# A change to a kernel

A Trainium2 kernel in Tile for eight cores. Each change is traced through the code before it is run; then its result is given, and at the end why.

## The inputs

From the reference program:

~~~python
kernel_name = 'mk_prb_d1_jaxref_r4_b65854'
~~~

The reference program's inputs, by name, type and shape, before any split over the cores:

~~~text
L0_attn_x: bfloat16 [2, 2048, 512]
L0_attn_in_proj_w: bfloat16 [2048, 512]
L0_attn_conv_w: bfloat16 [1024, 4]
L0_attn_conv_b: bfloat16 [1024]
L0_attn_x_proj_w: bfloat16 [1296, 1024]
L0_attn_dt_proj_w: bfloat16 [16, 16]
L0_attn_dt_proj_b: bfloat16 [16]
L0_attn_A_log: bfloat16 [16]
L0_attn_D: bfloat16 [16]
L0_attn_out_proj_w: bfloat16 [512, 1024]
L0_ffn_w1: bfloat16 [1408, 512]
L0_ffn_w2: bfloat16 [1408, 512]
L0_ffn_w3: bfloat16 [512, 1408]
~~~

## The kernel

This version passes the check below.

~~~python
import numpy as np
import ml_dtypes
from concourse import mybir
import concourse.bass as bass
BF = mybir.dt.bfloat16
F32 = mybir.dt.float32
AF = mybir.ActivationFunctionType
OP = mybir.AluOpType
PS = bass.MemoryType.PSUM
AX = mybir.AxisListType
def input_shard_spec():
    eight = (("core_a", "core_b", "hbm"), None)
    return {
        "L0_attn_in_proj_w": eight,
        "L0_ffn_w1": eight,
        "L0_ffn_w2": eight,
        "L0_ffn_w3": eight,
        "L0_attn_out_proj_w": eight,
    }
def _consts():
    bf = ml_dtypes.bfloat16
    k = np.arange(128)
    tri = (k[:, None] <= k[None, :]).astype(np.float32)
    cbf = np.concatenate([np.eye(128, dtype=np.float32), tri], axis=1).astype(bf)
    col = np.arange(2048) // 128
    r = np.arange(64)
    ind = np.where(((r % 32)[:, None] == col[None, :]) & (r % 32 < 16)[:, None], -1.0, 0.0).astype(bf)
    lsel = np.zeros((8, 512), np.float32)
    for e in range(2):
        for c in range(4):
            lsel[e * 4 + c, c * 128:(c + 1) * 128] = 1.0
    pc = np.zeros((8, 8), np.float32)
    for rank in range(8):
        q = rank % 4
        pc[rank, 0] = 1.0 if q > 0 else 0.0
        for j in range(3):
            pc[rank, 1 + j] = 0.0 if j < q else -30000.0
        pc[rank, 4] = 1.0 if q > 1 else 0.0
        pc[rank, 5] = 1.0 if q > 2 else 0.0
    return tri, cbf, ind, lsel.astype(bf), pc
def kernel(tc, ins, outs):
    nc = tc.nc
    out = outs[0].rearrange("b s d -> (b s) d")
    x = ins["L0_attn_x"].rearrange("b s d -> (b s) d")
    win, wxp = ins["L0_attn_in_proj_w"], ins["L0_attn_x_proj_w"]
    tri_d, cbf_d, ind_d, lsel_d, pc_d = (nc.inline_tensor(a, name=n) for a, n in zip(
        _consts(), ("k_tri", "k_cbf", "k_ind", "k_lsel", "k_pc")))
    stg = nc.dram_tensor("stg", [8, 128, 1056], BF)
    cst_d = nc.dram_tensor("cst_d", [2, 16, 512], BF)
    V, A, G, T, S = nc.vector, nc.scalar, nc.gpsimd, nc.tensor, nc.sync
    def heads(ap, n=8):
        return ap.rearrange("p (h q) -> p h q", h=n)
    def over(ap, n=8):
        return ap.unsqueeze(2).to_broadcast([128, n, 64])
    with (
        tc.tile_pool(name="P", bufs=1) as P,
        tc.tile_pool(name="W", bufs=2) as W,
        tc.tile_pool(name="mm", bufs=5, space=PS) as MM,
        tc.tile_pool(name="sm", bufs=3, space=PS) as SM,
    ):
        e_win = [P.tile([128, 8, 512], BF, name=f"e_win{i}", tag=f"t_win{i}") for i in range(2)]
        e_wx = P.tile([128, 8, 1024], BF, name="e_wx", tag="t_wx")
        e_wbc = P.tile([128, 8, 256], BF, name="e_wbc", tag="t_m3")
        e_w12 = P.tile([128, 8, 1408], BF, name="e_w12")
        e_w3o = P.tile([128, 8, 1216], BF, name="e_w3o")
        e_gam = P.tile([128, 8, 4], F32, name="e_gam")
        outg = nc.dram_tensor("outg", [4, 8, 128, 512], BF)
        shared = [e_win[0][:], e_win[1][:], e_wx[:], e_wbc[:], e_w12[:], e_w3o[:], e_gam[:], stg[:], outg[:]]
        with (
            tc.collective(replica_groups=[list(range(8))], shared_outs=shared, sems=12) as cc,
            tc.manual_schedule(engines={mybir.EngineType.PE, mybir.EngineType.Activation, mybir.EngineType.DVE,
                                        mybir.EngineType.Pool}),
        ):
            sems = list(cc.sems)
            def bcast(dst, src, acq=None, pat="R p f -> S p R f"):
                s = sems.pop(0)
                inc = cc.remote_dma_broadcast_einops(dst, src, remote_sem=s, repeat=pat)
                cc.wait_inc(s, inc, acquire=[dst if acq is None else acq])
            A.preload_act_table_set("natural_log_exp_and_others")
            pid = S.partition_id()
            natw = P.tile([128, 2, 512], BF, name="natw", tag="t_xd0")
            cbf = P.tile([128, 256], BF, name="cbf")
            ident, trib = cbf[:, 0:128], cbf[:, 128:256]
            A.dma_start(out=cbf[:], in_=cbf_d[:, :])
            A.dma_start(out=natw[:], in_=win.rearrange("(i p) d -> p i d", p=128))
            nat12 = P.tile([88, 4, 512], BF, name="nat12", tag="t_m0")
            nat3 = P.tile([64, 1408], BF, name="nat3")
            nato = P.tile([64, 1024], BF, name="nato")
            xt = P.tile([128, 5, 512], BF, name="xt")
            V.memset(xt[:, 4, :], 0.0)
            xr = x[bass.ds(pid * 512, 512), :].rearrange("(t p) d -> p t d", p=128)
            pcb = P.tile([128, 8], F32, name="pcb")
            cwr = P.tile([8, 5, 128], BF, name="cwr")
            natx = P.tile([128, 1024], BF, name="natx", tag="t_f0")
            natbc = P.tile([32, 1024], BF, name="natbc", tag="t_f2")
            wdt = P.tile([16, 1024], BF, name="wdt")
            dtwT = P.tile([16, 16], BF, name="dtwT")
            rows = P.tile([128, 48], BF, name="rows")
            S.dma_start(out=xt[0:3, 4, :], in_=x[bass.ds((pid * 512 + 4093) % 4096, 3), :])
            S.dma_start(out=xt[:, 0:2, :], in_=xr[:, 0:2])
            S.dma_start(out=xt[:, 2:4, :], in_=xr[:, 2:4])
            S.dma_start(out=cwr[:, 0:4, :].rearrange("m a b -> m (a b)"),
                        in_=ins["L0_attn_conv_w"].rearrange("(m p) k -> m (p k)", p=128))
            S.dma_start(out=cwr[:, 4, :], in_=ins["L0_attn_conv_b"][:].rearrange("(m p) -> m p", p=128))
            S.dma_start(out=pcb[:], in_=pc_d[bass.ds(pid, 1), :].to_broadcast([128, 8]))
            A.dma_start(out=nat12[:, 0:2, :], in_=ins["L0_ffn_w1"].rearrange("(b p) d -> p b d", p=88))
            A.dma_start(out=nat12[:, 2:4, :], in_=ins["L0_ffn_w2"].rearrange("(b p) d -> p b d", p=88))
            def late_loads(gate):
                A.copy(nat3[0:1, 0:1], gate)
                S.dma_start(out=nat3[:], in_=ins["L0_ffn_w3"][:, :])
                S.dma_start(out=natbc[:], in_=wxp[bass.ds(pid * 32 + 1040, 32), :])
                S.dma_start(out=natx[:], in_=wxp[bass.ds(pid * 128, 128), :])
                with nc.allow_non_contiguous_dma(reason="small weights"):
                    S.dma_start(out=wdt[:], in_=wxp[1024:1040, :])
                    S.dma_start(out=dtwT[:], in_=ins["L0_attn_dt_proj_w"].rearrange("h r -> r h"))
                for i, nm in enumerate(("L0_attn_dt_proj_b", "L0_attn_A_log", "L0_attn_D")):
                    S.dma_start(out=rows[:, i * 16:(i + 1) * 16], in_=ins[nm][:].partition_broadcast(128))
                S.dma_start(out=nato[:], in_=ins["L0_attn_out_proj_w"][:, :])
                S.dma_start(out=tri[:], in_=tri_d[:, :])
                S.dma_start(out=rx[0:64, :], in_=ind_d[:, :])
                S.dma_start(out=lx[64:72, :], in_=lsel_d[:, :])
            tri = P.tile([128, 128], F32, name="tri")
            ones = P.tile([128, 128], F32, name="ones")
            V.memset(ones[:], 1.0)
            rx = P.tile([72, 2048], BF, name="rx")
            lx = P.tile([72, 512], BF, name="lx")
            V.memset(lx[:], 0.0)
            gs = P.tile([128, 4], F32, name="gs")
            V.memset(gs[:], 0.0)
            junk = P.tile([88, 1408], BF, name="junk", tag="t_xd2")
            for i in range(2):
                pt = SM.tile([128, 512], BF, name="pt", tag="s")
                for kt in range(4):
                    T.transpose(pt[:, kt * 128:(kt + 1) * 128], natw[:, i, kt * 128:(kt + 1) * 128], ident)
                mw = P.tile([128, 512], BF, name=f"mw{i}")
                A.copy(mw[:], pt[:])
                if i == 0:
                    late_loads(mw[0:1, 0:1])
                bcast(e_win[i][:], mw[:])
            pcw = SM.tile([128, 5, 8], BF, name="pcw", tag="s")
            for k in range(5):
                src = cwr[:, 0:4, :].rearrange("m a b -> m (a b)").rearrange("m (p k) -> m k p", k=4)[:, k] if k < 4 \
                    else cwr[:, 4, :]
                T.transpose(pcw[:, k, :], src, ident[0:8, 0:8])
            cw = P.tile([128, 5, 8], F32, name="cw")
            st = P.tile([128, 5, 6], F32, name="st")
            mv = P.tile([128, 5, 2], F32, name="mv")
            rstd = P.tile([128, 5], F32, name="rstd")
            xn = P.tile([128, 5, 512], BF, name="xn", tag="t_m2")
            xT = P.tile([128, 4, 512], BF, name="xT")
            xTh = P.tile([128, 4, 4], BF, name="xTh")
            def xnorm(t):
                V.tensor_scalar(xn[:, t, :], xt[:, t, :], mv[:, t, 0:1], rstd[:, t:t + 1], OP.subtract, OP.mult)
            def xtrans(hf):
                pt = SM.tile([128, 4, 256], BF, name="pt", tag="s")
                for t in range(2):
                    for kt in range(4):
                        T.transpose(pt[:, kt, t * 128:(t + 1) * 128],
                                    xn[:, hf * 2 + t, kt * 128:(kt + 1) * 128], ident)
                return pt
            def gpart(i):
                if i < 2:
                    A.activation(junk[:, 0:1024].rearrange("p (a b) -> p a b", a=2), nat12[:, 2 * i:2 * i + 2, :],
                                 AF.Abs, accum_out=gs[0:88, i:i + 1])
                else:
                    A.activation(junk[0:64, :], nat3[:], AF.Abs, accum_out=gs[0:64, 2:3])
            V.bn_stats(out=st[:, 4, :], in_=xt[:, 4, :])
            for t in range(4):
                V.bn_stats(out=st[:, t, :], in_=xt[:, t, :])
            for t in range(5):
                V.bn_aggr(out=mv[:, t, :], in_=st[:, t, :])
            V.tensor_scalar(rstd[:], mv[:, :, 1], 1e-5, None, OP.add)
            gpart(0)
            A.activation(rstd[:], rstd[:], AF.Ln)
            A.activation(rstd[:], rstd[:], AF.Exp, scale=-0.5)
            gpart(1)
            A.preload_act_table_set("silu_and_others")
            V.tensor_copy(cw[:], pcw[:])
            xnorm(0)
            xnorm(1)
            p0 = xtrans(0)
            xnorm(2)
            xnorm(3)
            V.tensor_copy(xT[:, :, 0:256], p0[:])
            p1 = xtrans(1)
            V.tensor_copy(xT[:, :, 256:512], p1[:])
            V.tensor_scalar(rstd[:, 4:5], rstd[:, 4:5], pcb[:, 0:1], None, OP.mult)
            xnorm(4)
            pt = SM.tile([128, 4, 4], BF, name="pt", tag="s")
            for kt in range(4):
                T.transpose(pt[:, kt, :], xn[0:4, 4, kt * 128:(kt + 1) * 128], ident[0:4, 0:4])
            V.tensor_copy(xTh[:], pt[:])
            rowf = P.tile([128, 48], F32, name="rowf")
            def wi(z, m, kt):
                return e_win[m % 2][:, z * 4 + m // 2, kt * 128:(kt + 1) * 128]
            xb = P.tile([128, 8, 520], BF, name="xb", tag="t_m1")
            xbr = P.tile([128, 8, 512], BF, name="xbr", tag="t_xbr")
            sz = P.tile([128, 8, 512], BF, name="sz")
            dtW = P.tile([128, 8, 16], BF, name="dtW")
            mwx = P.tile([128, 8, 128], BF, name="mwx", tag="t_f1")
            mwbc = P.tile([128, 32, 8], BF, name="mwbc")
            conv = []
            def halo(par):
                ph = SM.tile([128, 4, 4], F32, name="ph", tag="s")
                for i in range(4):
                    for kt in range(4):
                        T.matmul(ph[:, i, :], lhsT=wi(0, 2 * i + par, kt), rhs=xTh[:, kt, :], start=kt == 0, stop=kt == 3)
                V.tensor_copy(xb[:, par:8:2, 1:4], ph[:, :, 0:3])
            def in_x(m):
                pm = MM.tile([128, 512], F32, name="pm", tag="m")
                for kt in range(4):
                    T.matmul(pm[:], lhsT=wi(0, m, kt), rhs=xT[:, kt, :], start=kt == 0, stop=kt == 3)
                A.copy(xb[:, m, 4:516], pm[:])
                if m < 2:
                    halo(m)
                t3 = W.tile([128, 512], BF, name="t3", tag="b1k", bufs=8)
                G.tensor_scalar(t3[:], xb[:, m, 4:516], cw[:, 3, m:m + 1], cw[:, 4, m:m + 1], OP.mult, OP.add)
                tk = []
                for k in range(3):
                    t_ = W.tile([128, 512], BF, name=f"t{k}", tag="b1k", bufs=8)
                    V.tensor_scalar(t_[:], xb[:, m, 1 + k:513 + k], cw[:, k, m:m + 1], None, OP.mult)
                    tk.append(t_)
                V.tensor_tensor(tk[0][:], tk[0][:], tk[1][:], OP.add)
                V.tensor_tensor(tk[2][:], tk[2][:], t3[:], OP.add)
                V.tensor_tensor(tk[0][:], tk[0][:], tk[2][:], OP.add)
                conv.append((m, tk[0]))
            def silu_x():
                m, t_ = conv.pop(0)
                A.activation(xbr[:, m, :], t_[:], AF.Silu)
            def in_z(m):
                pm = MM.tile([128, 512], F32, name="pm", tag="m")
                for kt in range(4):
                    T.matmul(pm[:], lhsT=wi(1, m, kt), rhs=xT[:, kt, :], start=kt == 0, stop=kt == 3)
                A.activation(sz[:, m, :], pm[:], AF.Silu)
            in_x(0)
            in_x(2)
            silu_x()
            in_x(4)
            silu_x()
            in_x(6)
            silu_x()
            pt = SM.tile([128, 8, 32], BF, name="pt", tag="s")
            for kt in range(8):
                T.transpose(pt[:, kt, :], natbc[:, kt * 128:(kt + 1) * 128], ident[0:32, 0:32])
            A.copy(mwbc[:].rearrange("p i k -> p k i"), pt[:])
            bcast(e_wbc[:], mwbc[:].rearrange("p a b -> p (a b)"))
            in_x(1)
            silu_x()
            pt = SM.tile([128, 8, 128], BF, name="pt", tag="s")
            for kt in range(8):
                T.transpose(pt[:, kt, :], natx[:, kt * 128:(kt + 1) * 128], ident)
            A.copy(mwx[:], pt[:])
            bcast(e_wx[:], mwx[:].rearrange("p a b -> p (a b)"))
            in_x(3)
            silu_x()
            in_x(5)
            silu_x()
            in_x(7)
            silu_x()
            in_z(0)
            gpart(2)
            bcast(e_gam[:], gs[:])
            in_z(2)
            silu_x()
            in_z(4)
            in_z(6)
            in_z(1)
            pw = SM.tile([128, 8, 16], F32, name="pw", tag="s")
            for kt in range(8):
                T.matmul(pw[:, kt, :], lhsT=wdt[:, kt * 128:(kt + 1) * 128], rhs=dtwT[:], start=True, stop=True)
            V.tensor_copy(dtW[:], pw[:])
            V.tensor_copy(rowf[:], rows[:])
            in_z(3)
            in_z(5)
            in_z(7)
            gsum = P.tile([128, 4], F32, name="gsum")
            thr = P.tile([128, 4], F32, name="thr")
            nthr = P.tile([128, 4], F32, name="nthr")
            qt = P.tile([88, 3456], BF, name="qt", tag="t_win1")
            q12 = qt[:, 0:2048].rearrange("p (a b) -> p a b", a=4)
            q3 = qt[0:64, 2048:3456]
            Drow = P.tile([128, 1024], BF, name="Drow")
            def quant():
                V.tensor_reduce(gsum[:], e_gam[:].rearrange("p r k -> p k r"), AX.X, OP.add)
                pg = SM.tile([128, 4], F32, name="pg", tag="s")
                T.matmul(pg[:], lhsT=ones[:], rhs=gsum[:], start=True, stop=True)
                V.tensor_scalar(thr[:], pg[:], 1.0 / 720896.0, 1e-8, OP.mult, OP.add)
                V.tensor_scalar(nthr[:], thr[:], -0.5, None, OP.mult)
                V.tensor_scalar(thr[:], thr[:], 0.5, None, OP.mult)
                for i in range(2):
                    G.tensor_scalar(q12[:, 2 * i:2 * i + 2, :], nat12[:, 2 * i:2 * i + 2, :], thr[0:88, i:i + 1], None,
                                    OP.is_gt)
                G.tensor_copy(heads(Drow[:], 16), over(rowf[:, 32:48], 16))
                G.tensor_scalar(q3, nat3[:], thr[0:64, 2:3], None, OP.is_gt)
            def quant12():
                for i in range(2):
                    V.scalar_tensor_tensor(q12[:, 2 * i:2 * i + 2, :], nat12[:, 2 * i:2 * i + 2, :], nthr[0:88, i:i + 1],
                                           q12[:, 2 * i:2 * i + 2, :], OP.is_lt, OP.subtract)
                mw12 = P.tile([128, 16, 4, 2, 11], BF, name="mw12", tag="t_m3")
                for hf in range(2):
                    pt = SM.tile([128, 2, 352], BF, name="pt", tag="s")
                    for k in range(2):
                        kt = hf * 2 + k
                        for a in range(4):
                            T.transpose(pt[:, k, a * 88:(a + 1) * 88], q12[:, a, kt * 128:(kt + 1) * 128],
                                        ident[0:88, 0:88])
                        V.tensor_scalar(mw12[:, :, kt].rearrange("p i w j -> p w i j"),
                                        pt[:, k, :].rearrange("p (w i j) -> p w i j", w=2, i=16), -1.0, None, OP.mult)
                bcast(e_w12[:], mw12[:].rearrange("p a b c d -> p (a b c d)"))
            def quant3():
                V.scalar_tensor_tensor(q3, nat3[:], nthr[0:64, 2:3], q3, OP.is_lt, OP.subtract)
                mw3o = P.tile([128, 19, 64], BF, name="mw3o", tag="t_m1")
                q3v = q3.rearrange("p (h j) -> p j h", j=11)
                pt = SM.tile([128, 8, 64], BF, name="pt", tag="s")
                for j in range(8):
                    T.transpose(pt[:, j, :], nato[:, j * 128:(j + 1) * 128], ident[0:64, 0:64])
                A.copy(mw3o[:, 11:19, :], pt[:])
                pt = SM.tile([128, 11, 64], BF, name="pt", tag="s")
                for j in range(11):
                    T.transpose(pt[:, j, :], q3v[:, j], ident[0:64, 0:64])
                V.tensor_scalar(mw3o[:, 0:11, :], pt[:], -0.5, None, OP.mult)
                bcast(e_w3o[:], mw3o[:].rearrange("p a b -> p (a b)"))
            wxv = e_wx[:].rearrange("p r (k c) -> p r k c", k=8)
            wbcv = e_wbc[:].rearrange("p r (i k) -> p (r i) k", k=8)
            kord = (0, 2, 4, 6, 1, 3, 5, 7)
            pd = SM.tile([128, 4, 16], F32, name="pd", tag="s")
            for t in range(4):
                for kt in kord:
                    T.matmul(pd[:, t, :], lhsT=xbr[:, kt, t * 128:(t + 1) * 128], rhs=dtW[:, kt, :],
                             start=kt == 0, stop=kt == 7)
            v = P.tile([128, 4, 16], F32, name="v")
            V.tensor_tensor(v[:], pd[:], rowf[:, 0:16].unsqueeze(1).to_broadcast([128, 4, 16]), OP.add)
            av = P.tile([128, 4, 16], F32, name="av")
            nA = P.tile([128, 16], F32, name="nA")
            A.preload_act_table_set("natural_log_exp_and_others")
            A.activation(nA[:], rowf[:, 16:32], AF.Exp)
            A.activation(av[:], v[:], AF.Abs)
            A.activation(av[:], av[:], AF.Exp, scale=-1.0)
            A.activation(av[:], av[:], AF.Ln, bias=1.0)
            dt = P.tile([128, 4, 16], F32, name="dt")
            V.scalar_tensor_tensor(dt[:], v[:], 0.0, av[:], OP.max, OP.add)
            a_ = P.tile([128, 4, 16], F32, name="a_")
            V.scalar_tensor_tensor(a_[:], dt[:], -1.0, nA[:].unsqueeze(1).to_broadcast([128, 4, 16]), OP.mult, OP.mult)
            bc = []
            for i in range(2):
                pm = MM.tile([128, 512], F32, name="pm", tag="m")
                for kt in kord:
                    T.matmul(pm[:], lhsT=wbcv[:, i * 128:(i + 1) * 128, kt], rhs=xbr[:, kt, :],
                             start=kt == 0, stop=kt == 7)
                t_ = P.tile([128, 512], BF, name=f"bc{i}")
                A.copy(t_[:], pm[:])
                bc.append(t_)
            BT, CT = bc
            Xdt, Xw, DX, F, M = [], [], [], [None], []
            def x_proj(t):
                xd = P.tile([128, 1024], BF, name=f"xd{t}", tag=f"t_xd{t}")
                xw = P.tile([128, 1024], BF, name=f"xw{t}", tag=f"t_xw{t}")
                dx = P.tile([128, 1024], BF, name=f"dx{t}")
                for g in range(2):
                    gs_ = slice(g * 512, (g + 1) * 512)
                    pm = MM.tile([128, 512], F32, name="pm", tag="m")
                    for kt in range(8):
                        T.matmul(pm[:], lhsT=xbr[:, kt, t * 128:(t + 1) * 128], rhs=wxv[:, 4 * g:4 * g + 4, kt, :],
                                 start=kt == 0, stop=kt == 7)
                    xp = W.tile([128, 512], BF, name="xp", tag="b1k", bufs=8)
                    A.copy(xp[:], pm[:])
                    hs = slice(t * 16 + 8 * g, t * 16 + 8 * g + 8)
                    V.tensor_tensor(heads(xw[:, gs_]), heads(pm[:]), over(wdt_[:, hs]), OP.mult)
                    V.tensor_tensor(heads(xd[:, gs_]), heads(pm[:]), over(dt[:, t, 8 * g:8 * g + 8]), OP.mult)
                    G.tensor_tensor(dx[:, gs_], xp[:], Drow[:, gs_], OP.mult)
                Xdt.append(xd)
                Xw.append(xw)
                DX.append(dx)
            def state(c):
                dst = msg[:, 0:1024] if c == 3 else P.tile([128, 1024], BF, name=f"F{c + 1}", tag=f"t_f{c}")[:]
                for g in range(2):
                    gs_ = slice(g * 512, (g + 1) * 512)
                    pm = MM.tile([128, 512], F32, name="pm", tag="m")
                    T.matmul(pm[:], lhsT=Btok[:, c, :], rhs=Xw[c][:, gs_], start=True, stop=True)
                    if c == 0:
                        A.copy(dst[:, gs_], pm[:])
                    else:
                        tmp = W.tile([128, 512], F32, name="ftmp", tag="f2k", bufs=6)
                        G.tensor_tensor(heads(tmp[:]), heads(F[c][:, gs_]), over(dch[:, c, 8 * g:8 * g + 8]), OP.mult)
                        V.tensor_tensor(dst[:, gs_], tmp[:], pm[:], OP.add)
                F.append(dst)
            def scores(i):
                c, g = divmod(i, 4)
                if g == 0:
                    M.append(P.tile([128, 2048], BF, name=f"M{c}", tag=f"t_m{(0, 2, 3, 1)[c]}"))
                gs_ = slice(g * 512, (g + 1) * 512)
                pm = MM.tile([128, 512], F32, name="pm", tag="m")
                T.matmul(pm[:], lhsT=lx[:, c * 128:(c + 1) * 128], rhs=rx[:, gs_], start=True, stop=True)
                r_ = W.tile([128, 512], F32, name="r_", tag="f2k", bufs=6)
                A.activation(r_[:], pm[:], AF.Relu, scale=-1.0)
                l_ = W.tile([128, 512], BF, name="l_", tag="b1k", bufs=8)
                A.activation(l_[:], r_[:], AF.Exp, scale=-1.0)
                V.tensor_tensor(heads(M[c][:, gs_], 4), heads(l_[:], 4),
                                Gm[:, c, :].unsqueeze(1).to_broadcast([128, 4, 128]), OP.mult)
            hid = P.tile([128, 11, 512], BF, name="hid", tag="t_wx")
            w12v = e_w12[:].rearrange("p r (i k w j) -> p (r i) k w j", k=4, w=2, j=11)
            def ffn(j):
                p1 = MM.tile([128, 512], F32, name="pm", tag="m")
                p2 = MM.tile([128, 512], F32, name="pm", tag="m")
                for w_, p_ in ((0, p1), (1, p2)):
                    for kt in range(4):
                        T.matmul(p_[:], lhsT=w12v[:, :, kt, w_, j], rhs=xT[:, kt, :], start=kt == 0, stop=kt == 3)
                th = W.tile([128, 512], BF, name="th", tag="b1k", bufs=8)
                A.activation(th[:], p1[:], AF.Tanh, scale=0.5)
                V.scalar_tensor_tensor(hid[:, j, :], th[:], 1.0, p2[:], OP.add, OP.mult)
            quant()
            pcs = SM.tile([128, 2, 64], F32, name="pcs", tag="s")
            af = a_[:].rearrange("p c h -> p (c h)")
            T.matmul(pcs[:, 0, :], lhsT=tri[:], rhs=af, start=True, stop=True)
            T.matmul(pcs[:, 1, :], lhsT=ones[:], rhs=af, start=True, stop=True)
            pct = SM.tile([16, 512], F32, name="pct", tag="s")
            for c in range(4):
                T.matmul(pct[:, c * 128:(c + 1) * 128], lhsT=a_[:, c, :], rhs=tri[:], start=True, stop=True)
            cs = P.tile([128, 2, 64], F32, name="cs")
            V.tensor_copy(cs[:], pcs[:])
            V.tensor_copy(lx[0:16, :], pct[:])
            V.tensor_tensor(lx[32:48, :], pct[:], lx[0:16, :], OP.subtract)
            S.dma_start(out=cst_d[0], in_=lx[0:16, :])
            S.dma_start(out=cst_d[1], in_=lx[32:48, :])
            for e in range(2):
                S.dma_start(out=rx[64 + 4 * e:68 + 4 * e, :].rearrange("c (h l) -> c h l", h=16),
                            in_=cst_d[e].rearrange("h (c l) -> c h l", c=4))
            wdec = P.tile([128, 64], F32, name="wdec")
            V.tensor_tensor(wdec[:], cs[:, 1, :], cs[:, 0, :], OP.subtract)
            A.activation(wdec[:], wdec[:], AF.Exp)
            wdt_ = P.tile([128, 64], F32, name="wdt_")
            V.tensor_tensor(wdt_[:], wdec[:], dt[:].rearrange("p c h -> p (c h)"), OP.mult)
            dch = P.tile([128, 4, 16], F32, name="dch")
            A.activation(dch[:].rearrange("p c h -> p (c h)"), cs[:, 1, :], AF.Exp)
            ecs = P.tile([128, 64], F32, name="ecs")
            A.activation(ecs[:], cs[:, 0, :], AF.Exp)
            msg = P.tile([128, 1056], BF, name="msg")
            V.tensor_reduce(msg[:, 1024:1056].bitcast(F32), cs[:, 1, :].rearrange("p (c h) -> p h c", c=4), AX.X, OP.add)
            pch = P.tile([128, 4, 16], F32, name="pch")
            V.tensor_copy(pch[:, 1, :], cs[:, 1, 0:16])
            for c in range(2, 4):
                V.tensor_tensor(pch[:, c, :], pch[:, c - 1, :], cs[:, 1, (c - 1) * 16:c * 16], OP.add)
            A.activation(pch[:, 1:4, :], pch[:, 1:4, :], AF.Exp)
            Btok = P.tile([128, 4, 128], BF, name="Btok")
            pt = SM.tile([128, 4, 128], BF, name="pt", tag="s")
            for c in range(4):
                T.transpose(pt[:, c, :], BT[:, c * 128:(c + 1) * 128], ident)
            A.copy(Btok[:], pt[:])
            Gm = P.tile([128, 4, 128], BF, name="Gm")
            x_proj(0)
            pgm = SM.tile([128, 4, 128], F32, name="pgm", tag="s")
            for c in range(4):
                cs_ = slice(c * 128, (c + 1) * 128)
                T.matmul(pgm[:, c, :], lhsT=BT[:, cs_], rhs=CT[:, cs_], start=True, stop=True)
            V.tensor_tensor(Gm[:], pgm[:], trib.unsqueeze(1).to_broadcast([128, 4, 128]), OP.mult)
            quant12()
            x_proj(1)
            state(0)
            quant3()
            scores(0)
            scores(1)
            x_proj(2)
            state(1)
            for i in range(2, 5):
                scores(i)
            x_proj(3)
            state(2)
            for i in range(5, 7):
                scores(i)
            ffn(0)
            state(3)
            bcast(stg[:], msg[:], pat="R p f -> S R p f")
            for j in range(1, 6):
                ffn(j)
                scores(6 + j)
            sin = P.tile([128, 3, 1056], BF, name="sin")
            S.dma_start(out=sin[:], in_=stg[bass.ds((pid // 4) * 4, 3), :, :].rearrange("r p f -> p r f"))
            Tj = [sin[:, j, 1024:1056].bitcast(F32) for j in range(3)]
            ew = P.tile([128, 3, 16], F32, name="ew")
            V.tensor_scalar(ew[:, 0, :], Tj[1], pcb[:, 4:5], pcb[:, 1:2], OP.mult, OP.add)
            V.scalar_tensor_tensor(ew[:, 0, :], Tj[2], pcb[:, 5:6], ew[:, 0, :], OP.mult, OP.add)
            V.tensor_scalar(ew[:, 1, :], Tj[2], pcb[:, 5:6], pcb[:, 2:3], OP.mult, OP.add)
            V.tensor_scalar(ew[:, 2, :], Tj[2], 0.0, pcb[:, 3:4], OP.mult, OP.add)
            A.activation(ew[:], ew[:], AF.Exp)
            Sc = [P.tile([128, 1024], BF, name=f"S{c}", tag=f"t_xw{c}") for c in range(4)]
            def carry0(g):
                gs_ = slice(g * 512, (g + 1) * 512)
                tj = []
                for j in range(3):
                    t_ = W.tile([128, 512], F32, name="t0", tag="f2k", bufs=6)
                    (G if j == 1 else V).tensor_tensor(heads(t_[:]), heads(sin[:, j, gs_]),
                                                       over(ew[:, j, 8 * g:8 * g + 8]), OP.mult)
                    tj.append(t_)
                V.tensor_tensor(tj[0][:], tj[0][:], tj[2][:], OP.add)
                V.tensor_tensor(Sc[0][:, gs_], tj[0][:], tj[1][:], OP.add)
            def carry(c, g):
                gs_ = slice(g * 512, (g + 1) * 512)
                E = V if g == 0 else G
                t_ = W.tile([128, 512], F32, name="t0", tag="f2k", bufs=6)
                E.tensor_tensor(heads(t_[:]), heads(Sc[0][:, gs_]), over(pch[:, c, 8 * g:8 * g + 8]), OP.mult)
                E.tensor_tensor(Sc[c][:, gs_], t_[:], F[c][:, gs_], OP.add)
            Yg = P.tile([128, 8, 512], BF, name="Yg", tag="t_xbr")
            w3v = e_w3o[:].rearrange("p r (j i) -> p j r i", j=19)
            outv = out.rearrange("(r t p) d -> t r p d", t=4, p=128)
            YX = []
            YXall = P.tile([128, 4, 1024], BF, name="yx", tag="t_win0")
            def y_off(c):
                yx = YXall[:, c, :]
                for g in range(2):
                    gs_ = slice(g * 512, (g + 1) * 512)
                    po = MM.tile([128, 512], F32, name="pm", tag="m")
                    T.matmul(po[:], lhsT=CT[:, c * 128:(c + 1) * 128], rhs=Sc[c][:, gs_], start=True, stop=True)
                    yt = W.tile([128, 512], BF, name="yt", tag="b1k", bufs=8)
                    V.tensor_tensor(heads(yt[:]), heads(po[:]), over(ecs[:, c * 16 + 8 * g:c * 16 + 8 * g + 8]), OP.mult)
                    G.tensor_tensor(yx[:, gs_], yt[:], DX[c][:, gs_], OP.add)
                YX.append(yx)
            def y_all(c):
                cs_ = slice(c * 128, (c + 1) * 128)
                for hf in range(2):
                    py = MM.tile([128, 4, 128], F32, name="py", tag="m")
                    for jj in range(4):
                        j = 4 * hf + jj
                        T.matmul(py[:, jj, :], lhsT=YX[c][:, j * 128:(j + 1) * 128], rhs=ident, start=True, stop=False,
                                 skip_group_check=True)
                        for h2 in range(2):
                            h = 2 * j + h2
                            T.matmul(py[64 * h2:64 * h2 + 64, jj, :], lhsT=Xdt[c][:, h * 64:(h + 1) * 64],
                                     rhs=M[c][:, h * 128:(h + 1) * 128], start=False, stop=True, skip_group_check=True)
                    V.tensor_tensor(Yg[:, 4 * hf:4 * hf + 4, cs_], py[:], sz[:, 4 * hf:4 * hf + 4, cs_], OP.mult)
            PO = []
            def ffn_down(t):
                po = MM.tile([128, 512], F32, name="pm", tag="m")
                for j in range(11):
                    T.matmul(po[:], lhsT=hid[:, j, t * 128:(t + 1) * 128], rhs=w3v[:, j], start=j == 0, stop=False)
                PO.append(po)
            def o_proj(t):
                po = PO[t]
                for j in range(8):
                    T.matmul(po[:], lhsT=Yg[:, j, t * 128:(t + 1) * 128], rhs=w3v[:, 11 + j], start=False, stop=j == 7)
                o_ = W.tile([128, 512], BF, name="o_", tag="b1k", bufs=8)
                V.tensor_tensor(o_[:], po[:], xt[:, t, :], OP.add)
                bcast(outg[t], o_[:], pat="R p f -> S R p f")
                S.dma_start(out=outv[t], in_=outg[t])
            carry0(0)
            carry0(1)
            ffn(6)
            scores(12)
            for c in range(1, 4):
                carry(c, 0)
                carry(c, 1)
                ffn(6 + c)
                scores(12 + c)
            y_off(0)
            ffn(10)
            y_off(1)
            ffn_down(0)
            y_all(0)
            ffn_down(1)
            y_off(2)
            y_all(1)
            o_proj(0)
            ffn_down(2)
            y_off(3)
            y_all(2)
            o_proj(1)
            ffn_down(3)
            y_all(3)
            o_proj(2)
            o_proj(3)
~~~

## The check

Each version is built for the chip and then run in the instruction-level simulator with its race detector on. The run must end, and the outputs must be finite and agree with the reference within bounds. A version can fail by a data race, a semaphore race, a deadlock, NaN or inf, wrong values, a read of memory that it has not written, or a refusal by the build. The simulator fills memory that was never written with NaN and refuses most reads of bytes that still belong to an earlier tile. Tile gives a tile its slot at its first write; tiles of one tag take their slots in the order in which the code first writes them, while other ready work may be reordered; a deadlock over slots is found when the kernel is built. The race detector takes semaphore waits and drains, with what follows from them, as order. Queue order serves between TensorE's matmuls and transposes, except in the row-tile case below; on another engine it does not order a compute instruction's write after an earlier compute instruction's read, whatever the distance. It also counts as data races, when nothing orders them, two engines on one PSUM bank and 32-partition quadrant, reads included; two matmuls from different row tiles of one tiling mode into one bank and quadrant; and two Pool instructions in which different Q7 cores both read or both write the same 16 partitions, the cores being counted from each operand's start partition. A wait on an engine's compute instruction covers its earlier compute instructions. Most reads of SBUF or PSUM bytes last written under another tensor's name are refused, padding included.

## Change 1, to the kernel above

~~~diff
--- before.py
+++ after.py
@@ -2,6 +2,8 @@
 import ml_dtypes
 from concourse import mybir
 import concourse.bass as bass
+from concourse.kernels.custom_comms.operand import get_peer_info
+from concourse.libnrt import ArmIdentity
 BF = mybir.dt.bfloat16
 F32 = mybir.dt.float32
 AF = mybir.ActivationFunctionType
@@ -69,7 +71,7 @@
         with (
             tc.collective(replica_groups=[list(range(8))], shared_outs=shared, sems=12) as cc,
             tc.manual_schedule(engines={mybir.EngineType.PE, mybir.EngineType.Activation, mybir.EngineType.DVE,
-                                        mybir.EngineType.Pool}),
+                                        mybir.EngineType.Pool, mybir.EngineType.SP}),
         ):
             sems = list(cc.sems)
             def bcast(dst, src, acq=None, pat="R p f -> S p R f"):
@@ -96,15 +98,15 @@
             wdt = P.tile([16, 1024], BF, name="wdt")
             dtwT = P.tile([16, 16], BF, name="dtwT")
             rows = P.tile([128, 48], BF, name="rows")
-            S.dma_start(out=xt[0:3, 4, :], in_=x[bass.ds((pid * 512 + 4093) % 4096, 3), :])
             S.dma_start(out=xt[:, 0:2, :], in_=xr[:, 0:2])
             S.dma_start(out=xt[:, 2:4, :], in_=xr[:, 2:4])
+            S.dma_start(out=xt[0:3, 4, :], in_=x[bass.ds((pid * 512 + 4093) % 4096, 3), :])
             S.dma_start(out=cwr[:, 0:4, :].rearrange("m a b -> m (a b)"),
                         in_=ins["L0_attn_conv_w"].rearrange("(m p) k -> m (p k)", p=128))
             S.dma_start(out=cwr[:, 4, :], in_=ins["L0_attn_conv_b"][:].rearrange("(m p) -> m p", p=128))
             S.dma_start(out=pcb[:], in_=pc_d[bass.ds(pid, 1), :].to_broadcast([128, 8]))
-            A.dma_start(out=nat12[:, 0:2, :], in_=ins["L0_ffn_w1"].rearrange("(b p) d -> p b d", p=88))
-            A.dma_start(out=nat12[:, 2:4, :], in_=ins["L0_ffn_w2"].rearrange("(b p) d -> p b d", p=88))
+            S.dma_start(out=nat12[:, 0:2, :], in_=ins["L0_ffn_w1"].rearrange("(b p) d -> p b d", p=88))
+            S.dma_start(out=nat12[:, 2:4, :], in_=ins["L0_ffn_w2"].rearrange("(b p) d -> p b d", p=88))
             def late_loads(gate):
                 A.copy(nat3[0:1, 0:1], gate)
                 S.dma_start(out=nat3[:], in_=ins["L0_ffn_w3"][:, :])
@@ -164,8 +166,7 @@
                                  AF.Abs, accum_out=gs[0:88, i:i + 1])
                 else:
                     A.activation(junk[0:64, :], nat3[:], AF.Abs, accum_out=gs[0:64, 2:3])
-            V.bn_stats(out=st[:, 4, :], in_=xt[:, 4, :])
-            for t in range(4):
+            for t in range(5):
                 V.bn_stats(out=st[:, t, :], in_=xt[:, t, :])
             for t in range(5):
                 V.bn_aggr(out=mv[:, t, :], in_=st[:, t, :])
@@ -184,12 +185,6 @@
             V.tensor_copy(xT[:, :, 0:256], p0[:])
             p1 = xtrans(1)
             V.tensor_copy(xT[:, :, 256:512], p1[:])
-            V.tensor_scalar(rstd[:, 4:5], rstd[:, 4:5], pcb[:, 0:1], None, OP.mult)
-            xnorm(4)
-            pt = SM.tile([128, 4, 4], BF, name="pt", tag="s")
-            for kt in range(4):
-                T.transpose(pt[:, kt, :], xn[0:4, 4, kt * 128:(kt + 1) * 128], ident[0:4, 0:4])
-            V.tensor_copy(xTh[:], pt[:])
             rowf = P.tile([128, 48], F32, name="rowf")
             def wi(z, m, kt):
                 return e_win[m % 2][:, z * 4 + m // 2, kt * 128:(kt + 1) * 128]
@@ -200,6 +195,13 @@
             mwx = P.tile([128, 8, 128], BF, name="mwx", tag="t_f1")
             mwbc = P.tile([128, 32, 8], BF, name="mwbc")
             conv = []
+            def halo_x():
+                V.tensor_scalar(rstd[:, 4:5], rstd[:, 4:5], pcb[:, 0:1], None, OP.mult)
+                xnorm(4)
+                pt = SM.tile([128, 4, 4], BF, name="pt", tag="s")
+                for kt in range(4):
+                    T.transpose(pt[:, kt, :], xn[0:4, 4, kt * 128:(kt + 1) * 128], ident[0:4, 0:4])
+                V.tensor_copy(xTh[:], pt[:])
             def halo(par):
                 ph = SM.tile([128, 4, 4], F32, name="ph", tag="s")
                 for i in range(4):
@@ -211,6 +213,8 @@
                 for kt in range(4):
                     T.matmul(pm[:], lhsT=wi(0, m, kt), rhs=xT[:, kt, :], start=kt == 0, stop=kt == 3)
                 A.copy(xb[:, m, 4:516], pm[:])
+                if m == 0:
+                    halo_x()
                 if m < 2:
                     halo(m)
                 t3 = W.tile([128, 512], BF, name="t3", tag="b1k", bufs=8)
@@ -232,8 +236,17 @@
                 for kt in range(4):
                     T.matmul(pm[:], lhsT=wi(1, m, kt), rhs=xT[:, kt, :], start=kt == 0, stop=kt == 3)
                 A.activation(sz[:, m, :], pm[:], AF.Silu)
+            gsum = P.tile([128, 4], F32, name="gsum")
+            thr = P.tile([128, 4], F32, name="thr")
+            nthr = P.tile([128, 4], F32, name="nthr")
+            qt = P.tile([88, 3456], BF, name="qt", tag="t_sin")
+            q12 = qt[:, 0:2048].rearrange("p (a b) -> p a b", a=4)
+            q3 = qt[0:64, 2048:3456]
+            Drow = P.tile([128, 1024], BF, name="Drow")
             in_x(0)
             in_x(2)
+            gpart(2)
+            bcast(e_gam[:], gs[:])
             silu_x()
             in_x(4)
             silu_x()
@@ -253,13 +266,21 @@
             bcast(e_wx[:], mwx[:].rearrange("p a b -> p (a b)"))
             in_x(3)
             silu_x()
+            V.tensor_reduce(gsum[:], e_gam[:].rearrange("p r k -> p k r"), AX.X, OP.add)
+            pg = SM.tile([128, 4], F32, name="pg", tag="s")
+            T.matmul(pg[:], lhsT=ones[:], rhs=gsum[:], start=True, stop=True)
+            V.tensor_scalar(thr[:], pg[:], 1.0 / 720896.0, 1e-8, OP.mult, OP.add)
+            V.tensor_scalar(nthr[:], thr[:], -0.5, None, OP.mult)
+            V.tensor_scalar(thr[:], thr[:], 0.5, None, OP.mult)
             in_x(5)
             silu_x()
             in_x(7)
             silu_x()
+            for i in range(2):
+                G.tensor_scalar(q12[:, 2 * i:2 * i + 2, :], nat12[:, 2 * i:2 * i + 2, :], thr[0:88, i:i + 1], None,
+                                OP.is_gt)
+            G.tensor_scalar(q3, nat3[:], thr[0:64, 2:3], None, OP.is_gt)
             in_z(0)
-            gpart(2)
-            bcast(e_gam[:], gs[:])
             in_z(2)
             silu_x()
             in_z(4)
@@ -270,28 +291,10 @@
                 T.matmul(pw[:, kt, :], lhsT=wdt[:, kt * 128:(kt + 1) * 128], rhs=dtwT[:], start=True, stop=True)
             V.tensor_copy(dtW[:], pw[:])
             V.tensor_copy(rowf[:], rows[:])
+            G.tensor_copy(heads(Drow[:], 16), over(rowf[:, 32:48], 16))
             in_z(3)
             in_z(5)
             in_z(7)
-            gsum = P.tile([128, 4], F32, name="gsum")
-            thr = P.tile([128, 4], F32, name="thr")
-            nthr = P.tile([128, 4], F32, name="nthr")
-            qt = P.tile([88, 3456], BF, name="qt", tag="t_win1")
-            q12 = qt[:, 0:2048].rearrange("p (a b) -> p a b", a=4)
-            q3 = qt[0:64, 2048:3456]
-            Drow = P.tile([128, 1024], BF, name="Drow")
-            def quant():
-                V.tensor_reduce(gsum[:], e_gam[:].rearrange("p r k -> p k r"), AX.X, OP.add)
-                pg = SM.tile([128, 4], F32, name="pg", tag="s")
-                T.matmul(pg[:], lhsT=ones[:], rhs=gsum[:], start=True, stop=True)
-                V.tensor_scalar(thr[:], pg[:], 1.0 / 720896.0, 1e-8, OP.mult, OP.add)
-                V.tensor_scalar(nthr[:], thr[:], -0.5, None, OP.mult)
-                V.tensor_scalar(thr[:], thr[:], 0.5, None, OP.mult)
-                for i in range(2):
-                    G.tensor_scalar(q12[:, 2 * i:2 * i + 2, :], nat12[:, 2 * i:2 * i + 2, :], thr[0:88, i:i + 1], None,
-                                    OP.is_gt)
-                G.tensor_copy(heads(Drow[:], 16), over(rowf[:, 32:48], 16))
-                G.tensor_scalar(q3, nat3[:], thr[0:64, 2:3], None, OP.is_gt)
             def quant12():
                 for i in range(2):
                     V.scalar_tensor_tensor(q12[:, 2 * i:2 * i + 2, :], nat12[:, 2 * i:2 * i + 2, :], nthr[0:88, i:i + 1],
@@ -408,7 +411,6 @@
                 th = W.tile([128, 512], BF, name="th", tag="b1k", bufs=8)
                 A.activation(th[:], p1[:], AF.Tanh, scale=0.5)
                 V.scalar_tensor_tensor(hid[:, j, :], th[:], 1.0, p2[:], OP.add, OP.mult)
-            quant()
             pcs = SM.tile([128, 2, 64], F32, name="pcs", tag="s")
             af = a_[:].rearrange("p c h -> p (c h)")
             T.matmul(pcs[:, 0, :], lhsT=tri[:], rhs=af, start=True, stop=True)
@@ -447,13 +449,13 @@
                 T.transpose(pt[:, c, :], BT[:, c * 128:(c + 1) * 128], ident)
             A.copy(Btok[:], pt[:])
             Gm = P.tile([128, 4, 128], BF, name="Gm")
+            quant12()
             x_proj(0)
             pgm = SM.tile([128, 4, 128], F32, name="pgm", tag="s")
             for c in range(4):
                 cs_ = slice(c * 128, (c + 1) * 128)
                 T.matmul(pgm[:, c, :], lhsT=BT[:, cs_], rhs=CT[:, cs_], start=True, stop=True)
             V.tensor_tensor(Gm[:], pgm[:], trib.unsqueeze(1).to_broadcast([128, 4, 128]), OP.mult)
-            quant12()
             x_proj(1)
             state(0)
             quant3()
@@ -473,7 +475,7 @@
             for j in range(1, 6):
                 ffn(j)
                 scores(6 + j)
-            sin = P.tile([128, 3, 1056], BF, name="sin")
+            sin = P.tile([128, 3, 1056], BF, name="sin", tag="t_sin")
             S.dma_start(out=sin[:], in_=stg[bass.ds((pid // 4) * 4, 3), :, :].rearrange("r p f -> p r f"))
             Tj = [sin[:, j, 1024:1056].bitcast(F32) for j in range(3)]
             ew = P.tile([128, 3, 16], F32, name="ew")
@@ -528,6 +530,7 @@
                                      rhs=M[c][:, h * 128:(h + 1) * 128], start=False, stop=True, skip_group_check=True)
                     V.tensor_tensor(Yg[:, 4 * hf:4 * hf + 4, cs_], py[:], sz[:, 4 * hf:4 * hf + 4, cs_], OP.mult)
             PO = []
+            PAS = {a.logical: a.pa for a in (ArmIdentity(k, n=128) for k in range(128))}
             def ffn_down(t):
                 po = MM.tile([128, 512], F32, name="pm", tag="m")
                 for j in range(11):
@@ -539,8 +542,18 @@
                     T.matmul(po[:], lhsT=Yg[:, j, t * 128:(t + 1) * 128], rhs=w3v[:, 11 + j], start=False, stop=j == 7)
                 o_ = W.tile([128, 512], BF, name="o_", tag="b1k", bufs=8)
                 V.tensor_tensor(o_[:], po[:], xt[:, t, :], OP.add)
-                bcast(outg[t], o_[:], pat="R p f -> S R p f")
-                S.dma_start(out=outv[t], in_=outg[t])
+                S.dma_start(out=outv[t, 0], in_=o_[:])
+                recv = sems.pop(0)
+                for arm in tc.SwitchCoreId([mybir.EngineType.Pool, mybir.EngineType.SP], n=128):
+                    rank, base = arm.logical % 8, arm.logical - arm.logical % 8
+                    if rank:
+                        to = get_peer_info(arm.pa, PAS[base])
+                        cc.remote_dma(outg[t, rank], o_[:], remote_sem=recv, pid=to.peer_pid, routing_id=to.peer_routing_id,
+                                      dma_engine_mask=to.peer_dma_mask)
+                    else:
+                        inc = sum(get_peer_info(PAS[base + r], arm.pa).peer_dma_mask.bit_count() for r in range(1, 8))
+                        cc.wait_inc(recv, inc, acquire=[outg[t]])
+                        S.dma_start(out=outv[t, 1:8], in_=outg[t, 1:8])
             carry0(0)
             carry0(1)
             ffn(6)
~~~

### Trace

1. Hunks, in order.
- Imports `get_peer_info` and `ArmIdentity`; SP joins `tc.manual_schedule`.
- The halo-row load moves behind the two `xr` loads; the `nat12` loads move from the ACT queue to SP.
- `bn_stats` runs t=0..4 in one loop; the `rstd[:, 4:5]`/`xnorm(4)`/`xTh` block becomes `halo_x()`, called in `in_x(0)`.
- `gsum`, `thr`, `nthr`, `qt`, `Drow` move up; `qt` changes tag `t_win1` → `t_sin`, shared with `sin`.
- `gpart(2)` and the `e_gam` broadcast move behind `in_x(2)`; the body of `quant()` is spread out, and its call goes.
- `quant12()` goes ahead of `x_proj(0)`.
- `PAS` is new. `o_proj` drops the broadcast: each core writes `outv[t, 0]`, ranks 1–7 send to rank 0 of their group, and rank 0 copies `outv[t, 1:8]`.

2. SP now runs in program order. Can its head block what it waits for? The halo-row load waits for `V.memset(xt[:, 4, :], 0.0)`, which has no input. `nat12` has no earlier owner in `t_m0`. The `nat3` load follows `A.copy(nat3[0:1, 0:1], gate)`; that needs `mw0`, the transposes, `natw` and `cbf`, both loaded on the ACT queue. Nothing there waits for a later SP load. `lx[64:72]` waits for the memset of `lx`. The next SP work, `cst_d`, depends on V and PE. No cycle appears.

3. Does `halo_x` deliver `xTh` in time? In `in_x(0)` the order is four matmuls, the `xb` copy, `halo_x()`, then `halo(0)`, which reads `xTh`. `halo_x` writes all of `xTh` by `V.tensor_copy(xTh[:], pt[:])`. `rstd[:, 4:5]` was written by the Ln/Exp pair over all five columns, and `mv[:, 4]` by the aggregation loop. `pcb` is loaded on SP ahead of `nat12`. `halo(1)` runs in `in_x(1)`, later. The data are the same as before.

4. The `s` ring has three slots. Around `in_x(0)` the sequence is p0, p1, the halo `pt`, `ph`. Each is drained by a V copy issued before a fourth tile is needed: p0 by `xT[:, :, 0:256]`, p1 by the second half, `pt` by the copy to `xTh`. Later `pg` sits between the `mwx` transposes and `pw`, and is read by `V.tensor_scalar(thr[:], pg[:], ...)`. No tile is held over a later demand that its own drain needs.

5. The threshold exchange. `gpart(2)` reads `nat3` after its SP load and fills `gs[0:64, 2:3]`; gpart 0 and 1 wrote columns 0 and 1, and the memset covers the rest. The broadcast reads all of `gs`, and nothing writes it afterwards. `junk` (88 rows of `t_xd2`) is still ahead of `xd2`. V's `tensor_reduce` after `in_x(3)` waits for all ranks' gamma, which each rank sends after only `in_x(2)`; no rank's send depends on another's gamma. Abs was already used while the silu set was active in the earlier code's `gpart(2)`, and the table-load pass inserts a load where one is needed.

6. Readers of the thresholds: `G.tensor_scalar(q12...)` and `q3` come after `in_x(7)`. `thr` is scaled by 0.5 in its last V write before them; `nthr` is taken before that scaling. Values equal the old ones. The Pool operands all start at partition 0, so each Q7 core keeps its own 16 partitions. `Drow` is written after `V.tensor_copy(rowf[:], rows[:])`, and first read in `x_proj(0)`.

7. Tag `t_sin`: `qt` needs 3456·2 = 6912 bytes, `sin` 3·1056·2 = 6336. The slot grows 576 bytes over the old `sin`, and `t_win1` keeps 8192 for `e_win[1]`. Growth is small. First writes: `qt` by Pool, then `sin` by DMA after `ffn(5)`. The last readers of `qt` are the `q3v` transposes in `quant3`, issued before. The SP DMA can wait for them, and it overwrites all of `sin`, so no stale bytes are read.

8. `quant12` ahead of `x_proj(0)`: `mw12` takes `t_m3` from `e_wbc`, whose last reads are the two `bc` matmul groups, already issued. M2 takes `t_m3` later, at `scores(8)`. M0 takes `t_m0` at `scores(0)`, after `quant12` has read `nat12`. Is `wdt_` still ready for `x_proj(0)`? It is written above both.

9. Semaphore count: win0, win1, gam, wbc, wx, w12, w3o, stg make 8; four `recv` make 12, equal to `sems=12`. Each is popped once, so no two exchanges share one. The pop order changes alike on every core.

10. Gather, t=0. A core with rank 3 takes `to = get_peer_info(arm.pa, PAS[base])` and sends `o_` into `outg[0, 3]` of rank 0. Rank 0 waits for the sum over r=1..7 of the mask bits from `get_peer_info(PAS[base + r], arm.pa)`: same argument order (sender, receiver), so the amounts match if one engine yields one increment. Rank 0 reads `outg[0, 1:8]`, exactly the seven written blocks; `outg[0, 0]` stays unread. t=3 is the same with the last semaphore. Sending uses Pool and waiting uses SP, both listed in the switch. The builder's rules for it are not printed.

11. Pool blocks on `o_` of t=0 before `y_off(3)`. That `o_` needs V and PE work issued earlier: `y_all(0)`, `ffn_down(0)`, and the e_w3o receipt. None depends on the later `y_off(3)` Pool op. Rank 0's SP wait for t=0 holds only later SP stores. `o_` has eight `b1k` slots and is read by DMAs that the tile's release covers.

12. What do ranks 1–7 hold in `out`? Each writes its own block at `outv[t, 0]` and leaves `outv[t, 1:8]` unwritten; before, every rank wrote all of it. If the comparison reads every core's copy, those would be NaN and wrong rows. The printed lines do not state which core's copy is compared. The explicit per-group root, and a local store placed at index 0 whatever the rank, fit an output taken from rank 0 of each group. Rank 0's copy is complete: index 0 locally, 1–7 from peers.

13. Weighing: steps 2–11 find no race, cycle, stale read or changed value. The riskiest new access is rank 0's read of `outg[t, 1:8]`, closed by `cc.wait_inc(recv, inc, acquire=[outg[t]])`. The remaining risk is the incomplete copy on ranks 1–7, which would show first as NaN, and the builder's treatment of the switch. The forecast is a pass, with moderate confidence.

Verdict before the run: it passes the check (chance of passing: 66 in 100).

### Result

The version passed the check.

## Why change 1 passed

A near version produced NaN or inf:

~~~text
concourse.bass_interp.WorkerFailure: Worker process crashed during simulation: 2 (exit code 1), 3 (exit code 1), 4 (exit code 1), 5 (exit code 1), 6 (exit code 1), 7 (exit code 1), 8 (exit code 1)
Worker 2 raised bass_rust.NonfiniteError: outg has 458752 nan elements, 100%
(The other workers' errors are in this exception's `raised`, and on stderr.)
~~~

From that version to this one:

~~~diff
--- before.py
+++ after.py
@@ -545,5 +545,5 @@
                 S.dma_start(out=outv[t, 0], in_=o_[:])
                 recv = sems.pop(0)
-                for arm in tc.SwitchCoreId([mybir.EngineType.Pool], n=128):
+                for arm in tc.SwitchCoreId([mybir.EngineType.Pool, mybir.EngineType.SP], n=128):
                     rank, base = arm.logical % 8, arm.logical - arm.logical % 8
                     if rank:
@@ -554,5 +554,5 @@
                         inc = sum(get_peer_info(PAS[base + r], arm.pa).peer_dma_mask.bit_count() for r in range(1, 8))
                         cc.wait_inc(recv, inc, acquire=[outg[t]])
-                S.dma_start(out=outv[t, 1:8], in_=outg[t, 1:8])
+                        S.dma_start(out=outv[t, 1:8], in_=outg[t, 1:8])
             carry0(0)
             carry0(1)
~~~

The gather's receive buffer was the easiest place to break. Only rank 0 of each group of eight gets data in `outg`: the `if rank:` arm pushes to `outg[t, rank]` of the group's base core, and nothing writes `outg` on ranks 1–7. What keeps this right is that `S.dma_start(out=outv[t, 1:8], in_=outg[t, 1:8])` stands inside the `else:` arm, with `mybir.EngineType.SP` in the switch, so only rank 0 reads. That read follows `cc.wait_inc(recv, inc, acquire=[outg[t]])`. The call holds no engine; it makes the later read of `outg[t]` wait for this arm's count, summed over the seven senders.

In the near version the switch listed only Pool and the copy stood after the join, so every core ran it. The message fits: 7·128·512 = 458752 elements, all NaN, in `outg`, which is exactly one `outg[t, 1:8]` never written. Seven workers, 2 to 8, failed and worker 1 did not: likely ranks 1–7 and rank 0. The wait could not help there, since it orders a read but supplies no data. The rule, that the simulator fills never-written memory with NaN, comes from the check's description; the message shows it for `outg`.

On a chip. No chip run of this version is shown, and a pass in the simulator leaves that open.

The trace in hindsight. The forecast was right. Steps 10 and 12 decided it: rank 0 reads "exactly the seven written blocks", and ranks 1–7 leave `outv[t, 1:8]` unwritten. Neither says why ranks 1–7 do not read `outg`; the line's place in the `else:` arm closes that. Recounted: 8 broadcasts plus 4 `recv` are 12; `qt` is 6912 bytes, `sin` 6336, the difference 576. The result settles the doubt in step 12 that unwritten rows on ranks 1–7 might be compared, and the one in step 10 about the builder's treatment of the switch. Step 12 leaned on a guess about which copy counts.

To carry over. When a broadcast becomes a gather to one rank, check that each read of the receive buffer sits in that rank's arm, with the reading engine in the switch; a wait after the join does not fill the buffer on the other cores.
